# A change to a kernel

A Trainium2 kernel in raw Bass for eight cores. Each change is traced through the code before it is run; then its result is given, and at the end why.

## The inputs

From the reference program:

~~~python
kernel_name = 'mk_seq_postln_d1_jaxref_1024_5d4c30'
~~~

The reference program's inputs, by name, type and shape, before any split over the cores:

~~~text
L0_attn_hidden_states: float32 [16, 2048, 1024]
L0_attn_ln1_g: float32 [1024]
L0_attn_ln1_b: float32 [1024]
L0_attn_wq: float32 [1024, 1024]
L0_attn_bq: float32 [1024]
L0_attn_wk: float32 [1024, 1024]
L0_attn_bk: float32 [1024]
L0_attn_wv: float32 [1024, 1024]
L0_attn_bv: float32 [1024]
L0_attn_wproj: float32 [1024, 1024]
L0_attn_bproj: float32 [1024]
L0_attn_ln2_g: float32 [1024]
L0_attn_ln2_b: float32 [1024]
L0_attn_w1: float32 [1024, 4096]
L0_attn_b1: float32 [4096]
L0_attn_w2: float32 [4096, 1024]
L0_attn_b2: float32 [1024]
L0_ffn_router_w: float32 [8, 1024]
L0_ffn_Wg: float32 [8, 2816, 1024]
L0_ffn_Wu: float32 [8, 2816, 1024]
L0_ffn_Wd: float32 [8, 1024, 2816]
~~~

## The kernel

This version passes the check below. Parts that the changes do not touch are left out, as marked.

~~~python
import numpy as np
import ml_dtypes
from contextlib import ExitStack
import concourse.bass as bass
import concourse.mybir as mybir
from concourse.bass_utils import run_bass_kernel_spmd
from concourse.bass import IndirectOffsetOnAxis
from concourse.alu_op_type import AluOpType as ALU
F32 = mybir.dt.float32
BF16 = mybir.dt.bfloat16
I32 = mybir.dt.int32
U32 = mybir.dt.uint32
AF = mybir.ActivationFunctionType
AX = mybir.AxisListType
HID = 1024
HD = 64
EPS = 1e-5
E_EXP = 8
I_MOE = 2816
I_FFN = 4096
KB = 1024
TB = 128
SKIP = float(1 << 22)
NW1, NW2 = 4, 2
NWC = NW1 + NW2
def windows_for(S):
    return [(max(0, i - 128), min(S, i + 384)) for i in range(0, S, 256)]
def alpha_table(S):
    wins = windows_for(S)
    nw = len(wins)
    al = np.arange(256, dtype=np.float64) / 255.0
    row = np.zeros(512 * nw, dtype=np.float64)
    for w, (start, end) in enumerate(wins):
        L = end - start
        ov = 0 if w == 0 else 256
# ... lines 36 to 43 left out
    row = np.concatenate([row[0:1024], row[512 * (nw - 1):]])
    out = np.broadcast_to(row.astype(np.float32), (128, 1536))
    return np.ascontiguousarray(out.astype(ml_dtypes.bfloat16))
def build_program(S=2048, NSEQ=2):
    nc = bass.Bass("TRN2", target_bir_lowering=False)
    NT = S // 128
    NFB = NSEQ * S // 512
    wins = windows_for(S)
    NW = len(wins)
    NTOK = NSEQ * S
    NTA = NTOK // 128
    NBLK = 2 * NTOK // TB + E_EXP - 1
    INFO_ROWS = E_EXP * NTOK + NBLK * TB
# ... lines 57 to 62 left out
    wq = din("wq", [HID, HID], F32)
# ... lines 64 to 73 left out
    d_alpha = din("c_alpha", [128, 1536], BF16)
    d_sel = din("c_sel", [128, 32 * 128], BF16)
# ... lines 76 to 93 left out
    info_hbm = nc.dram_tensor("info_hbm", [INFO_ROWS, 4], I32, kind="Internal").ap()
# ... lines 95 to 98 left out
    with ctx:
        base = (nc.sbuf_base + 31) // 32 * 32
        def place(name, shape, dtype, offset):
            return nc.alloc_sbuf_tensor_at(name, list(shape), dtype, offset=base + offset)
        def sem(name):
            return ctx.enter_context(nc.semaphore(name))
        PB = 200 * KB
        ident = place("ident", [128, 128], BF16, PB)
        ones = place("ones", [128, 128], BF16, PB + 256)
# ... lines 108 to 111 left out
        spot = {"at": PB + 960}
        def small(name, width, dtype):
            at = spot["at"]
            spot["at"] = at + (width * (2 if dtype is BF16 else 4) + 31) // 32 * 32
            return place(name, [128, width], dtype, at)
        c_ln1 = small("c_ln1", 16, F32)
        mx = small("mx", 48, F32)
        nm = [small(f"nm{b}", 128, BF16) for b in range(2)]
# ... lines 120 to 141 left out
        rowi = [small(f"rowi{b}", 8, I32) for b in range(2)]
        info_o = [small(f"info_o{b}", 32, I32) for b in range(2)]
        info_g = [small(f"info_g{b}", 4, I32) for b in range(4)]
# ... lines 145 to 158 left out
        same = small("same", 72, F32)
        wbs = small("wbs", 72, F32)
        wbd = small("wbd", 72, F32)
        vidx = small("vidx", 72, I32)
        W1 = 32 * KB
        xnT = place("xnT", [128, 8 * S], BF16, 0)
# ... lines 165 to 184 stand in the diff
        c_bproj = place("bproj", [128, HID], F32, W1 + 20 * KB)
        c_b2c = place("b2c", [128, HID], F32, W1 + 24 * KB)
        c_pb2 = place("pb2", [128, HID], F32, W1 + 28 * KB)
        xbA = [place(f"xbA{b}", [128, HID], F32, W1 + 32 * KB + b * 4 * KB) for b in range(2)]
        w1s = place("w1s", [128, 8 * I_FFN], BF16, 0)
        w2s = place("w2s", [128, 32 * HID], BF16, 64 * KB)
        h1T = place("h1T", [128, 32 * 512], BF16, 128 * KB)
        xn2T = place("xn2T", [128, 8 * 512], BF16, 160 * KB)
        xn2 = [place(f"xn2{b}", [128, HID], BF16, 168 * KB + b * 2 * KB) for b in range(2)]
        o_in = [place(f"o_in{b}", [128, HID], BF16, 172 * KB + b * 2 * KB) for b in range(4)]
        rt = [place(f"rt{b}", [128, HID], F32, 180 * KB + b * 4 * KB) for b in range(3)]
        x1b = [place(f"x1b{b}", [128, HID], BF16, 192 * KB + b * 2 * KB) for b in range(2)]
        x1T = [place(f"x1T{b}", [128, HID], BF16, 196 * KB + b * 2 * KB) for b in range(2)]
        wup = [place(f"wup{c}", [128, 11264], BF16, c * 22 * KB) for c in range(NW1)]
        wdn = [place(f"wdn{c}", [128, 11264], BF16, (88 + c * 22) * KB) for c in range(NW2)]
        xgt = [place(f"xgt{b}", [128, HID], BF16, 132 * KB + b * 2 * KB) for b in range(2)]
        xgT = [place(f"xgT{b}", [128, HID], BF16, 136 * KB + b * 2 * KB) for b in range(2)]
# ... lines 202 to 204 left out
        rg = [place(f"rg{b}", [128, HID], F32, 156 * KB + b * 4 * KB) for b in range(2)]
        outb = [place(f"outb{b}", [128, HID], F32, 164 * KB + b * 4 * KB) for b in range(2)]
        widx = place("widx", [128, NBLK * NWC], I32, 172 * KB)
# ... lines 208 to 210 left out
        pp = [ctx.enter_context(nc.psum_tensor(f"pp{i}", [128, 1024], F32)) for i in range(4)]
        psb = [pp[i // 2][:, 512 * (i % 2):512 * (i % 2) + 512] for i in range(8)]
        pbT = psb[7].bitcast(BF16)
        pbX = [psb[6].bitcast(BF16), pbT]
        pbL = psb[3].bitcast(BF16)
# ... lines 216 to 221 left out
        s_bv = sem("bv_in")
# ... lines 223 to 227 left out
        s_e0 = sem("ln1_transpose_out")
        s_w = [sem(f"w_in{b}") for b in range(2)]
        s_qkmm = sem("qkv_mm")
        s_qkev = sem("qk_out")
        s_vev = sem("v_out")
        s_mxm = sem("row_scores_mm")
        s_mxr = sem("row_max")
        s_nm = sem("row_max_tile")
        s_mtr = sem("row_max_transposed")
        s_mte = sem("row_max_out")
        s_ac = sem("att_const_in")
# ... lines 239 to 245 stand in the diff
        s_xu = [sem(f"xu_in{b}") for b in range(2)]
        s_pmm = sem("proj_mm")
        s_pev = sem("proj_out")
        s_pst = [sem(f"proj_stored{b}") for b in range(2)]
        s_w1 = [sem(f"w1_in{c}") for c in range(8)]
# ... lines 251 to 298 left out
        def stage_end(eng, who):
            n = stages["n"].get(who, 0) + 1
            stages["n"][who] = n
            eng.drain().then_inc(s_stage, 1)
            eng.wait_ge(s_stage, 5 * n)
# ... lines 304 to 316 stand in the diff
                                 (c_b1, d_b1), (c_tri, d_tri), (c_iota, d_iota), (c_ln2, d_ln2), (c_ln1, d_ln1)):
                    sp.dma_start(out=dst[:], in_=src).then_inc(s_const, 16)
            for tt in range(NT):
                n = s * NT + tt
# ... lines 321 to 331 stand in the diff
                b = n % 2
                v.wait_ge(*x_in(n))
                for h in range(2):
                    v.bn_stats(bst1[:, 6 * h:6 * h + 6], x0t[n % 3][:, 512 * h:512 * h + 512])
                v.drain()
                v.bn_aggr(mv1[b][:], bst1[:])
                v.drain()
                v.tensor_scalar(var1[b][:], mv1[b][:, 1:2], EPS, None, ALU.add).then_inc(s_var1, 1)
            def norm(tt):
                n = s * NT + tt
                b = n % 2
                v.wait_ge(s_rs1, n + 1)
                if n >= 2:
                    v.wait_ge(s_t0, n - 1)
                v.tensor_scalar(xn1[b][:], x0t[n % 3][:], mv1[b][:, 0:1], rs1[b][:],
                                ALU.subtract, ALU.mult).then_inc(s_xn1, 1)
# ... lines 348 to 354 stand in the diff
                    return
                for part in range(0 if j else 1, 3 if j < NKV - 1 else 2):
# ... lines 357 to 383 stand in the diff
                for b in range(2):
                    v.memset(nm[b][:], 0.0)
            stats(0)
            for tt in range(4):
# ... lines 388 to 394 stand in the diff
                    stats(4 * tb + 4 + i // 4)
                if tb < 3 and i % 4 == 2:
# ... lines 397 to 406 stand in the diff
                n = s * NT + tt
                a.wait_ge(s_t0, n + 1)
                for kk in range(8):
                    lo = S * kk + 128 * tt
                    i = a.activation(xnT[:, lo:lo + 128], pbL[:, 128 * kk:128 * kk + 128], AF.Identity,
                                     bias=c_ln1[:, 8 + kk:9 + kk], scale=c_ln1[:, kk:kk + 1])
                i.then_inc(s_e0, 1)
            def row_max_out(t):
                n = s * NT + t
                a.wait_ge(s_mtr, n + 1)
                a.activation(mT[:, 128 * t:128 * t + 128], pbL[:, 0:128], AF.Copy).then_inc(s_mte, 1)
            if s == 0:
                a.wait_ge(s_zero, 1)
                a.dma_start(out=info_hbm.rearrange("(p n) f -> p (n f)", p=128), in_=skipt[:]).then_inc(s_zst, 16)
# ... lines 421 to 423 left out
            for G in range(96):
                tb, i = G // 16, G % 16
                if G < 64:
                    dst, bias = (qT, c_bq) if i < 8 else (kT, c_bk)
                    j = i % 8
# ... lines 429 to 492 stand in the diff
            if s == 0:
                t.wait_ge(s_const, 16 * 9)
            for tt in range(4):
                ln1_rows(tt)
            for G in range(96):
                tb, i, pk = G // 16, G % 16, G % 3
                if i == 0 and tb < 4:
                    t.wait_ge(s_e0, s * NT + 4 * tb + 4)
                if G == 0:
                    t.wait_ge(s_w[0], 16 * (2 * s + 1))
                if G == 8:
                    t.wait_ge(s_w[1], 16 * (s + 1))
                if G == 64:
                    t.wait_ge(s_w[0], 16 * (2 * s + 2))
                if G >= 67:
# ... lines 508 to 516 stand in the diff
                        m = t.matmul(psb[pk], wb[:, 1024 * kk + 128 * j:1024 * kk + 128 * j + 128],
                                     xnT[:, S * kk + 512 * tb:S * kk + 512 * tb + 512],
                                     start=(kk == 0), stop=(kk == 7))
                    else:
                        tt, ob = (G - 64) // 2, G % 2
                        m = t.matmul(psb[pk], xnT[:, S * kk + 128 * tt:S * kk + 128 * tt + 128],
                                     wbuf[0][:, 1024 * kk + 512 * ob:1024 * kk + 512 * ob + 512],
# ... lines 524 to 537 stand in the diff
        tiles_to = np.concatenate([[0], np.cumsum([ktiles[w] for w, hp in units])]).astype(int).tolist()
        NS = tiles_to[-1]
        def sp_att(sp, s):
            pass
        w_up2, wub2, w_dn2, wdb2 = (w.rearrange("r (a c) -> (r a) c", c=512).rearrange("(q a) c -> q (a c)", a=4)
                                    for w in (w_up, wub_hbm, w_dn, wdb_hbm))
        NCU, NCD = E_EXP * NW1 * 11 // 2, E_EXP * NW2 * 11 // 2
        w12 = [(w1b_hbm.rearrange("r (a c) -> (r a) c", c=2048), w1.rearrange("r (a c) -> (r a) c", c=2048)),
# ... lines 546 to 553 stand in the diff
                g.wait_ge(s_cv[i % 4], 16 * (i // 4))
            if i < NCF:
                (dst, src), r = w12[i // 16], 128 * (i % 16)
            elif i < NCF + NCU:
                dst, src, r = wub2, w_up2, 128 * (i - NCF)
            else:
                dst, src, r = wdb2, w_dn2, 128 * (i - NCF - NCU)
            g.dma_start(out=dst[r:r + 128, :], in_=src[r:r + 128, :]).then_inc(s_cv[i % 4], 16)
        def pool_att(g, s):
            g.dma_start(out=wbufP[:].rearrange("p (kk o) -> p kk o", kk=8),
# ... lines 564 to 575 stand in the diff
                    k = 128 * (16 * (w % 2) + 2 * hp + r)
                    t.matmul(dst[:, 512 * r:512 * r + L], c_sel[64 * r:64 * r + 64, k:k + 128],
                             mT[64 * r:64 * r + 64, start:end], start=True, stop=False)
                for r in range(2):
# ... lines 580 to 585 stand in the diff
                L, n = end - start, s * NU + u
                if kt == 0 and n >= 2:
# ... lines 588 to 613 stand in the diff
                n = s * NU + u
                b = n % 2
                if step == 0:
# ... lines 617 to 624 stand in the diff
            for u, (w, hp) in enumerate(units):
                L, n = wins[w][1] - wins[w][0], s * NU + u
                for kt in range(ktiles[w]):
                    m = s * NS + tiles_to[u] + kt
                    if kt == 0 and n >= 2:
                        a.wait_ge(s_av, n - 1)
                    a.wait_ge(s_sc, m + 1)
                    a.activation(ex[n % 2][kt][:].rearrange("p (r q) -> p r q", r=2)[:, :, 0:L],
                                 pp[m % 2][:].rearrange("p (r q) -> p r q", r=2)[:, :, 0:L], AF.Exp,
# ... lines 634 to 645 stand in the diff
                v.wait_ge(s_wr, n + 1)
# ... lines 647 to 662 stand in the diff
            for tt in range(NT):
                b, n = tt % 2, s * NT + tt
                sp.wait_ge(s_pev, 2 * n + 2)
                sp.dma_start(out=base_hbm[128 * n:128 * n + 128, :], in_=base_t[b][:]).then_inc(s_pst[b], 16)
                sp.dma_start(out=o_hbm[128 * n:128 * n + 128, :], in_=o_bf[b][:]).then_inc(s_pst[b], 16)
            for b in range(2):
                sp.wait_ge(s_pst[b], 32 * (s + 1) * NT // 2)
        def act_proj(a, s):
            for tt in range(NT):
                if tt >= 2:
                    a.wait_ge(s_pev, s * 2 * NT + 2 * (tt - 1))
                a.dma_start(out=x0t2[tt % 2][:], in_=x[s, 128 * tt:128 * tt + 128, :]).then_inc(s_xu[tt % 2], 16)
# ... lines 675 to 685 stand in the diff
                    pk = (g + 1) % 2
                    lo, hi = 512 * ob, 512 * ob + 512
                    v.wait_ge(s_pmm, s * 2 * NT + g + 1)
                    if ob == 0 and s * NT + tt >= 2:
                        v.wait_ge(s_pst[b], 32 * (s * NT // 2 + tt // 2))
# ... lines 691 to 696 stand in the diff
                tt, ob, pk = g // 2, g % 2, (g + 1) % 2
                if g >= 2:
                    t.wait_ge(s_pev, s * 2 * NT + g - 1)
                for kk in range(8):
                    i = t.matmul(psb[pk][:], ctxT[:, S * kk + 128 * tt:S * kk + 128 * tt + 128],
                                 wbufP[:, 1024 * kk + 512 * ob:1024 * kk + 512 * ob + 512],
                                 start=(kk == 0), stop=(kk == 7))
                i.then_inc(s_pmm, 1)
        def sp_ffn(sp):
            def o_rows(k):
                for ti in range(4):
                    n = 4 * k + ti
                    if k:
                        sp.wait_ge(s_xn, n - 3)
                    sp.dma_start(out=o_in[ti][:], in_=o_hbm[128 * n:128 * n + 128, :]).then_inc(s_oin[ti], 16)
            def base_rows(n):
                if n >= 3:
                    sp.wait_ge(s_rst[n % 3], 16 * (n // 3))
                    sp.wait_ge(s_x1b, n - 2)
                sp.dma_start(out=rt[n % 3][:], in_=base_hbm[128 * n:128 * n + 128, :]).then_inc(s_bs[n % 3], 16)
# ... lines 717 to 719 left out
            for k in range(NFB):
                if k + 1 < NFB:
                    o_rows(k + 1)
                for ti in range(4):
                    n = 4 * k + ti
                    sp.wait_ge(s_x1, n + 1)
                    sp.dma_start(out=r_hbm[128 * n:128 * n + 128, :], in_=rt[n % 3][:]).then_inc(s_rst[n % 3], 16)
                    sp.wait_ge(s_x1b, n + 1)
                    sp.dma_start(out=xb_hbm[128 * n:128 * n + 128, :], in_=x1b[n % 2][:]).then_inc(s_xst[n % 2], 16)
                    if n + 3 < NTA:
                        base_rows(n + 3)
            for b in range(3):
                sp.wait_ge(s_rst[b], 16 * ((NTA + 2 - b) // 3))
            for b in range(2):
                sp.wait_ge(s_xst[b], 16 * NTA // 2)
        def act_ffn(a):
# ... lines 736 to 744 left out
            for k in range(NFB):
                for ii in range(32):
                    a.wait_ge(s_f1, 32 * k + ii + 1)
                    a.activation(h1T[:, 512 * ii:512 * ii + 512], psb[(40 * k + ii) % 4][:], AF.Gelu,
# ... lines 749 to 755 left out
        pbY = psb[6][:].bitcast(BF16)
        def pe_ffn(t):
            def ln2_rows(n):
# ... lines 759 to 761 left out
                for j in range(8):
                    i = t.transpose(pbT[:, 128 * j:128 * j + 128], xn2[n % 2][:, 128 * j:128 * j + 128], ident[:])
# ... lines 764 to 779 left out
            def rank(k):
# ... lines 781 to 784 left out
                t.matmul(psb[4][:, 32:64], ones[:], maskb[:], start=True, stop=True).then_inc(s_rk, 1)
# ... lines 786 to 829 left out
        def dve_ffn(v):
            def stats2(k):
# ... lines 832 to 839 left out
                v.tensor_scalar(var2[:], mv2[:].rearrange("p (t f) -> p t f", f=2)[:, :, 1], EPS, None,
                                ALU.add).then_inc(s_var2, 1)
            def norm2(n):
# ... lines 843 to 846 left out
                v.tensor_scalar(xn2[n % 2][:], o_in[ti][:], mv2[:, 2 * ti:2 * ti + 1], rs2[:, ti:ti + 1],
                                ALU.subtract, ALU.mult).then_inc(s_xn, 1)
# ... lines 849 to 855 left out
            def ffn_out(k, gi):
# ... lines 857 to 861 left out
                v.tensor_tensor(ap, psb[(40 * k + 32 + gi) % 4][:], ap, ALU.add).then_inc(s_f2ev, 1)
                v.drain()
                v.bn_stats(bst[:, 6 * h:6 * h + 6], ap)
            def ln3(n):
# ... lines 866 to 869 left out
                v.tensor_scalar(var_e[b][:], mv[b][:, 1:2], EPS, None, ALU.add).then_inc(s_var3, 1)
                v.wait_ge(s_rs3, n + 1)
                v.tensor_scalar(rt[n % 3][:], rt[n % 3][:], mv[b][:, 0:1], rst[b][:],
                                ALU.subtract, ALU.mult).then_inc(s_x1, 1)
# ... lines 874 to 882 left out
            def route(k):
# ... lines 884 to 889 left out
                v.tensor_copy(lg4[:], psb[5][:, 0:32]).then_inc(s_lgc, 1)
# ... lines 891 to 908 left out
                v.tensor_tensor(maskb[:].rearrange("p (t e) -> p t e", t=4), ohv[:, :, 0, :], ohv[:, :, 1, :],
                                ALU.add).then_inc(s_rmk, 1)
# ... lines 911 to 923 left out
                for ti in range(4):
                    dst = bases[:, 8 * ti + 8:8 * ti + 16] if ti < 3 else base8[:]
# ... lines 926 to 1048 left out
        def pool_moe(g, bc_info, bc_wu, bc_wd, bc_tok):
# ... lines 1050 to 1053 left out
            def down_in(b, c):
                at = NWC * b + NW1 + c
# ... lines 1056 to 1121 left out
        def pe_moe(t):
# ... lines 1123 to 1140 left out
            for b in range(NBLK):
                xT = xgT[b % 2]
                t.wait_ge(s_te, 7 * b if b else 1)
                for c in range(NG):
# ... lines 1145 to 1147 left out
                    for kk in range(8):
                        piece, at = (8 * c + kk) // NU8, (8 * c + kk) % NU8
# ... lines 1150 to 1175 left out
        def act_moe(a):
            def x_rows(b):
                m = 7 * b - 1 if b else 0
                a.wait_ge(s_xtr, b + 1)
                a.activation(xgT[b % 2][:], pbX[m % 2], AF.Copy).then_inc(s_te, 1)
            def h_rows(b, j):
# ... lines 1182 to 1184 left out
                a.activation(hT[:, 512 * j:512 * j + w], pbX[m % 2][:, 0:w], AF.Copy).then_inc(s_te, 1)
# ... lines 1186 to 1201 left out
        def dve_moe(v):
            def finish(b):
                v.wait_ge(s_rstd, b + 1)
                if b >= 2:
                    v.wait_ge(s_ysc[b % 2], 16 * (b // 2))
                v.tensor_scalar(outb[b % 2][:], rg[b % 2][:], mv[b % 2][:, 0:1], rst[b % 2][:],
                                ALU.subtract, ALU.mult).then_inc(s_ob, 1)
            for b in range(NBLK):
                for j in range(6):
                    if j == 2 and b:
                        finish(b - 1)
                    n = 6 * b + j
                    w = 512 if j < 5 else 256
                    ups = psb[(NG * b + 2 * j + 1) % 4][:, 0:512] if j < 5 else psb[(NG * b + 10) % 4][:, 256:512]
                    v.wait_ge(s_silu, n + 1)
                    v.wait_ge(s_p1, NG * b + min(2 * j + 2, NG))
                    v.tensor_tensor(h_tm[:, 512 * j:512 * j + w], silu_t[n % 2][:, 0:w], ups,
                                    ALU.mult).then_inc(s_h, 1)
                v.wait_ge(s_rg[b % 2], 16 * (b // 2 + 1))
                for half in range(2):
                    ap = rg[b % 2][:, 512 * half:512 * half + 512]
                    v.wait_ge(s_dn, 2 * b + half + 1)
                    v.scalar_tensor_tensor(ap, psb[4 + half][:], info_g[b % 4][:, 3:4].bitcast(F32), ap,
                                           ALU.mult, ALU.add).then_inc(s_dev, 1)
# ... lines 1226 to 1230 left out
                v.tensor_scalar(var_e[b % 2][:], mv[b % 2][:, 1:2], EPS, None, ALU.add).then_inc(s_var, 1)
            finish(NBLK - 1)
        block = ctx.enter_context(nc.Block())
        @block.tensor
        def pe_program(t):
            with nc.allow_low_precision(reason="bf16 operands per problem tolerance"):
                for s in range(NSEQ):
# ... lines 1238 to 1247 left out
        def act_program(a):
            with nc.allow_low_precision(reason="bf16 operands per problem tolerance"):
                for s in range(NSEQ):
# ... lines 1251 to 1260 left out
        def dve_program(v):
            with nc.allow_low_precision(reason="bf16 operands per problem tolerance"):
                for s in range(NSEQ):
# ... lines 1264 to 1274 left out
        def pool_program(g):
            bc_info = g.to_reg(INFO_ROWS - 1)
            bc_wu = g.to_reg(E_EXP * NW1 * 128 - 1)
            bc_wd = g.to_reg(E_EXP * NW2 * 128 - 1)
            bc_tok = g.to_reg(NTOK - 1)
            for s in range(NSEQ):
                pool_qkv(g, s)
# ... lines 1282 to 1287 stand in the diff
            pool_moe(g, bc_info, bc_wu, bc_wd, bc_tok)
        @block.sync
        def sp_program(sp):
            for s in range(NSEQ):
                sp_qkv(sp, s)
                stage_end(sp, "sp")
                sp_att(sp, s)
                stage_end(sp, "sp")
                sp_proj(sp, s)
                stage_end(sp, "sp")
            sp_ffn(sp)
            stage_end(sp, "sp")
# ... lines 1300 to 1306 left out
def iota_table(ntok):
# ... lines 1308 to 1314 left out
    t[:, 152:216] = np.tril(np.ones((8, 8), np.float32)).reshape(1, 64)
# ... lines 1316 to 1333 left out
def _prep_inputs(kw, shard_x, w_up, w_dn):
    bf = ml_dtypes.bfloat16
    rep = lambda a: np.ascontiguousarray(
        np.broadcast_to(np.asarray(a, np.float32), (128, a.shape[-1])))
    S = shard_x.shape[1]
    m = {
        "x": np.ascontiguousarray(shard_x, dtype=np.float32),
        "wq": np.ascontiguousarray(kw["L0_attn_wq"], np.float32),
# ... lines 1342 to 1350 left out
        "c_ones": np.ones((128, 128), dtype=np.float32).astype(bf),
        "c_alpha": alpha_table(S),
        "c_sel": sel_table(),
# ... lines 1354 to 1357 left out
        "c_bv": rep(kw["L0_attn_bv"]),
# ... lines 1359 to 1370 left out
def kernel(**kw):
    x_full = np.asarray(kw["L0_attn_hidden_states"], np.float32)
    B, S, _ = x_full.shape
# ... lines 1374 to 1380 left out
~~~

## The check

Each version is built for the chip and then run in the instruction-level simulator with its race detector on. The run must end, and the outputs must be finite and agree with the reference within bounds. A version can fail by a data race, a semaphore race, a deadlock, NaN or inf, wrong values, a read of memory that it has not written, or a refusal by the build. The simulator fills memory that was never written with NaN and refuses most reads of bytes that still belong to an earlier tile.

## Change 1, to the kernel above

~~~diff
--- before.py
+++ after.py
@@ -165,20 +165,20 @@
         ctxT = place("ctx", [128, 8 * S], BF16, 0)
         qT = place("qT", [128, 8 * S], BF16, W1)
         kT = place("kT", [128, 8 * S], BF16, W1 + 32 * KB)
-        v_aug = place("v_aug", [128, NT * 1536], BF16, 96 * KB)
-        wbuf = [place(f"wbuf{b}", [128, 8 * 1024], BF16, 144 * KB + b * 16 * KB) for b in range(2)]
-        skipt = place("skipt", [128, INFO_ROWS * 4 // 128], I32, 144 * KB)
-        x0t = [place(f"x0t{b}", [128, HID], F32, 176 * KB + b * 4 * KB) for b in range(3)]
-        xn1 = [place(f"xn1{b}", [128, HID], BF16, 188 * KB + b * 2 * KB) for b in range(2)]
-        c_bv = place("bv", [128, HID], F32, 192 * KB)
-        mT = place("mT", [128, S], BF16, 196 * KB)
-        ex = [[place(f"ex{b}{kt}", [128, 1024], BF16, (144 + 8 * b + 2 * kt) * KB) for kt in range(4)]
+        v_tm = place("v_tm", [128, NT * 1024], BF16, 96 * KB)
+        wbuf = [place(f"wbuf{b}", [128, 8 * 1024], BF16, 128 * KB + b * 16 * KB) for b in range(2)]
+        skipt = place("skipt", [128, INFO_ROWS * 4 // 128], I32, 128 * KB)
+        ex = [[place(f"ex{b}{kt}", [128, 1024], BF16, (128 + 8 * b + 2 * kt) * KB) for kt in range(4)]
               for b in range(2)]
-        c_sel = place("sel_row", [128, 32 * 128], BF16, 160 * KB)
-        c_alpha = place("alpha", [128, 1536], BF16, 168 * KB)
-        tmp256 = [place(f"tmp{b}", [128, 256], BF16, 171 * KB + b * 512) for b in range(2)]
-        rec = [place(f"rec{b}", [128, 512], F32, 172 * KB + b * 2 * KB) for b in range(2)]
-        wbufP = place("wbufP", [128, 8 * 1024], BF16, 176 * KB)
+        wbufP = place("wbufP", [128, 8 * 1024], BF16, 144 * KB)
+        x0t = [place(f"x0t{b}", [128, HID], F32, 160 * KB + b * 4 * KB) for b in range(3)]
+        xn1 = [place(f"xn1{b}", [128, HID], BF16, 172 * KB + b * 2 * KB) for b in range(2)]
+        c_bv = place("bv", [128, HID], F32, 176 * KB)
+        mT = place("mT", [128, S], BF16, 180 * KB)
+        c_sel = place("sel_row", [128, 32 * 128], BF16, 184 * KB)
+        c_alpha = place("alpha", [128, 1536], BF16, 192 * KB)
+        tmp256 = [place(f"tmp{b}", [128, 256], BF16, 195 * KB + b * 512) for b in range(2)]
+        rec = [place(f"rec{b}", [128, 512], F32, 196 * KB + b * 2 * KB) for b in range(2)]
         base_t = [place(f"base{b}", [128, HID], F32, W1 + b * 4 * KB) for b in range(2)]
         o_bf = [place(f"obf{b}", [128, HID], BF16, W1 + 8 * KB + b * 2 * KB) for b in range(2)]
         x0t2 = [place(f"x0u{b}", [128, HID], F32, W1 + 12 * KB + b * 4 * KB) for b in range(2)]
@@ -239,7 +239,10 @@
         s_sc = sem("score_mm")
         s_ex = sem("exp_out")
         s_av = sem("value_mm")
+        s_ln = sem("den_read")
         s_wr = sem("den_inverse")
+        s_xa = sem("x_plus_bproj")
+        s_rr = sem("right_scores_even")
         s_ctx = sem("ctx_read")
         s_wp = sem("wproj_in")
         s_pc = sem("proj_const_in")
@@ -304,13 +307,11 @@
         def key_block(j):
             return max(0, 256 * j - 128), min(S, 256 * j + 128)
         NKV = S // 256 + 1
-        NF = 16 * NT
+        TQ = 9
+        NPQ = 8 * TQ
+        NFS = 2 * NPQ + 24 * (NT - 1 - TQ) + 16
         def x_in(n):
             return s_x0[n % 3], 16 * (n // 3 + 1)
-        def fills(G):
-            if G < 32:
-                return (0, 0) if G < 16 else (G - 16, G - 15)
-            return min(NF, 16 + 4 * (G - 32)), min(NF, 20 + 4 * (G - 32))
         def sp_qkv(sp, s):
             if s == 0:
                 for dst, src in ((ident, d_ident), (ones, d_ones), (c_bq, d_bq), (c_bk, d_bk),
@@ -321,11 +322,24 @@
                 if n >= 3:
                     sp.wait_ge(s_xn1, n - 2)
                 sp.dma_start(out=x0t[n % 3][:], in_=x[s, 128 * tt:128 * tt + 128, :]).then_inc(s_x0[n % 3], 16)
-                if tt == 3:
+                if s == 0 and tt == 3:
                     sp.dma_start(out=c_bv[:], in_=d_bv).then_inc(s_bv, 16)
-            sp.wait_ge(s_qkmm, s * 96 + 64)
-            sp.dma_start(out=c_sel[:], in_=d_sel).then_inc(s_ac, 16)
-            sp.dma_start(out=c_alpha[:], in_=d_alpha).then_inc(s_ac, 16)
+            if s == 0:
+                sp.dma_start(out=c_sel[:], in_=d_sel).then_inc(s_ac, 16)
+                sp.dma_start(out=c_alpha[:], in_=d_alpha).then_inc(s_ac, 16)
+        def row_max_tile(v, s, t):
+            n, j = s * NT + t, (t + 1) // 2
+            parts = mx[:].rearrange("p (h b) -> p h b", b=3)
+            dst = nm[n % 2][:].rearrange("p (r a h) -> p r a h", r=2, a=4)
+            if n >= 2:
+                v.wait_ge(s_mtr, n - 1)
+            v.drain()
+            for part in range(0 if j else 1, 2 if j < NKV - 1 else 1):
+                i = v.tensor_tensor(dst[:, :, (j - 1 + part) % 2, :],
+                                    parts[:, :, part].unsqueeze(1).broadcast_to([128, 2, 16]),
+                                    parts[:, :, part + 1].unsqueeze(1).broadcast_to([128, 2, 16]), ALU.max)
+            i.then_inc(s_nm, 1)
+            v.drain()
         def dve_qkv(v, s):
             def stats(tt):
                 n = s * NT + tt
@@ -348,7 +362,7 @@
             def row_max(f):
                 t, h = f // 16, f % 16
                 j = (t + 1) // 2
-                v.wait_ge(s_mxm, s * NF + f + 1)
+                v.wait_ge(s_mxm, s * NFS + f + 1)
                 if 2 <= j <= NKV - 3:
                     v.tensor_reduce(mx[:, 3 * h:3 * h + 3], pp[2 + f % 2][:, 0:768].rearrange("p (b k) -> p b k", b=3),
                                     AX.X, ALU.max).then_inc(s_mxr, 1)
@@ -357,27 +371,11 @@
                     lo, hi = (e - (256 * j - 384) for e in key_block(j - 1 + part))
                     i = v.tensor_reduce(mx[:, 3 * h + part:3 * h + part + 1], pp[2 + f % 2][:, lo:hi], AX.X, ALU.max)
                 i.then_inc(s_mxr, 1)
-            def row_max_tile(t):
-                n, j = s * NT + t, (t + 1) // 2
-                parts = mx[:].rearrange("p (h b) -> p h b", b=3)
-                dst = nm[n % 2][:].rearrange("p (r a h) -> p r a h", r=2, a=4)
-                if n >= 2:
-                    v.wait_ge(s_mtr, n - 1)
-                v.drain()
-                for part in range(0 if j else 1, 2 if j < NKV - 1 else 1):
-                    i = v.tensor_tensor(dst[:, :, (j - 1 + part) % 2, :],
-                                        parts[:, :, part].unsqueeze(1).broadcast_to([128, 2, 16]),
-                                        parts[:, :, part + 1].unsqueeze(1).broadcast_to([128, 2, 16]), ALU.max)
-                i.then_inc(s_nm, 1)
-                v.drain()
             def v_out(g):
                 tt, ob = g // 2, g % 2
-                dst = v_aug[:, 1536 * tt + 768 * ob:1536 * tt + 768 * ob + 768]
                 v.wait_ge(s_qkmm, s * 96 + 64 + g + 1)
-                v.tensor_tensor(dst.rearrange("p (h a d) -> p h a d", h=4, a=3)[:, :, 0:3:2, :],
-                                psb[(64 + g) % 3].rearrange("p (h a d) -> p h a d", h=4, a=2),
-                                c_bv[:, 512 * ob:512 * ob + 512].rearrange("p (h a d) -> p h a d", h=4, a=2),
-                                ALU.add).then_inc(s_vev, 1)
+                v.tensor_tensor(v_tm[:, 1024 * tt + 512 * ob:1024 * tt + 512 * ob + 512], psb[(64 + g) % 3],
+                                c_bv[:, 512 * ob:512 * ob + 512], ALU.add).then_inc(s_vev, 1)
             if s == 0:
                 v.memset(half_neg[:], -0.5)
                 v.memset(skipt[:], int(SKIP)).then_inc(s_zero, 1)
@@ -388,7 +386,7 @@
                 if tt < 3:
                     stats(tt + 1)
                 norm(tt)
-            v.wait_ge(s_bv, 16 * (s + 1))
+            v.wait_ge(s_bv, 16)
             for G in range(96):
                 tb, i = G // 16, G % 16
                 if tb < 3 and i % 4 == 0:
@@ -397,10 +395,12 @@
                     norm(4 * tb + 4 + i // 4)
                 if G > 64:
                     v_out(G - 65)
-                for f in range(*fills(G)):
-                    row_max(f)
-                    if f % 16 == 15:
-                        row_max_tile(f // 16)
+                if G >= 24:
+                    P = G - 24
+                    row_max(2 * P)
+                    row_max(2 * P + 1)
+                    if P % 8 == 7:
+                        row_max_tile(v, s, P // 8)
             v_out(31)
         def act_qkv(a, s):
             def ln1_out(tt):
@@ -429,64 +429,58 @@
                     a.wait_ge(s_qkmm, s * 96 + G + 1)
                     a.activation(dst[:, S * j + 512 * tb:S * j + 512 * tb + 512], psb[G % 3], AF.Identity,
                                  bias=bias[:, j:j + 1]).then_inc(s_qkev, 1)
+                if G >= 35 and G % 8 == 3:
+                    row_max_out((G - 35) // 8)
                 if tb < 3 and i % 4 == 3:
                     ln1_out(4 * tb + 4 + i // 4)
-                if G >= 34 and G % 4 == 2 and (G - 34) // 4 < NT - 1:
-                    row_max_out((G - 34) // 4)
-            row_max_out(NT - 1)
+            row_max_out(TQ - 1)
         def pool_qkv(g, s):
+            def w_in(b, src):
+                g.dma_start(out=wbuf[b][:].rearrange("p (kk o) -> p kk o", kk=8),
+                            in_=src.rearrange("(kk p) o -> p kk o", p=128)).then_inc(s_w[b], 16)
             if s == 0:
                 g.dma_start(out=c_rt[:].rearrange("p (kk e) -> p kk e", kk=8),
                             in_=router_t.rearrange("(kk p) e -> p kk e", p=128)).then_inc(s_rt, 16)
                 g.wait_ge(s_zst, 16)
-            def w_in(b, src):
-                g.dma_start(out=wbuf[b][:].rearrange("p (kk o) -> p kk o", kk=8),
-                            in_=src.rearrange("(kk p) o -> p kk o", p=128)).then_inc(s_w[b], 16)
-            w_in(0, wq)
+            if s == 0:
+                w_in(0, wq)
             w_in(1, wk)
-            c = s * (NCQ + NCA)
             for tt in range(NT):
                 n = s * NT + tt
                 g.wait_ge(s_var1, n + 1)
                 g.tensor_tensor(rs1[n % 2][:], var1[n % 2][:], half_neg[:, 0:1], ALU.pow).then_inc(s_rs1, 1)
-                if s == 0 and tt == 3:
-                    g.memset(v_aug[:].rearrange("p (h a d) -> p h a d", a=3, d=64)[:, :, 1, :], 1.0)
-                if tt >= 4:
-                    for i in range(3):
-                        convert(g, c + 3 * (tt - 4) + i)
             g.wait_ge(s_qkmm, s * 96 + 56)
             w_in(0, wv)
-            for i in range(3 * (NT - 4), NCQ):
-                convert(g, c + i)
+            for i in range(NCQ):
+                convert(g, s * (NCQ + NCA) + i)
         def pe_qkv(t, s):
             def ln1_rows(tt):
                 n = s * NT + tt
                 t.wait_ge(s_xn1, n + 1)
                 if n:
                     t.wait_ge(s_e0, n)
-                if s * NT + max(0, tt - 11):
-                    t.wait_ge(s_mte, s * NT + max(0, tt - 11))
+                if tt >= 12:
+                    t.wait_ge(s_mte, s * NT + (tt - 10) // 2)
                 for j in range(8):
                     i = t.transpose(pbL[:, 128 * j:128 * j + 128], xn1[n % 2][:, 128 * j:128 * j + 128], ident[:])
                 i.then_inc(s_t0, 1)
-            def row_scores(f):
-                tt, h = f // 16, f % 16
-                j, r, c0, dst = (tt + 1) // 2, 64 * (h % 2), S * (h // 2), pp[2 + f % 2]
-                n = s * NF + f
-                if n >= 2:
-                    t.wait_ge(s_mxr, n - 1)
+            def row_scores(P):
+                tt, c0 = P // 8, S * (P % 8)
+                j, n = (tt + 1) // 2, s * NFS + 2 * P
+                if P:
+                    t.wait_ge(s_mxr, n)
                 first, at = max(0, 256 * j - 384), 256 * j - 384
-                mid, last = min(S, 256 * j + 128), min(S, 256 * j + 384)
-                i = t.matmul(dst[:, first - at:mid - at], qT[r:r + 64, c0 + 128 * tt:c0 + 128 * tt + 128],
+                mid, last = 256 * j + 128, 256 * j + 384
+                for r in (0, 64):
+                    t.matmul(pp[2 + r // 64][:, first - at:512], qT[r:r + 64, c0 + 128 * tt:c0 + 128 * tt + 128],
                              kT[r:r + 64, c0 + first:c0 + mid], start=True, stop=True)
-                if j < NKV - 1:
-                    i = t.matmul(dst[:, 512:512 + last - mid], qT[r:r + 64, c0 + 128 * tt:c0 + 128 * tt + 128],
-                                 kT[r:r + 64, c0 + mid:c0 + last], start=True, stop=True)
-                i.then_inc(s_mxm, 1)
+                for r in (0, 64):
+                    t.matmul(pp[2 + r // 64][:, 512:768], qT[r:r + 64, c0 + 128 * tt:c0 + 128 * tt + 128],
+                             kT[r:r + 64, c0 + mid:c0 + last], start=True, stop=True).then_inc(s_mxm, 1)
             def row_max_rows(tt):
                 n = s * NT + tt
                 t.wait_ge(s_nm, n + 1)
-                t.wait_ge(s_e0, s * NT + min(NT, tt + 12))
+                t.wait_ge(s_e0, s * NT + min(NT, 2 * tt + 12))
                 if n:
                     t.wait_ge(s_mte, n)
                 t.transpose(pbL[:, 0:128], nm[n % 2][:], ident[:]).then_inc(s_mtr, 1)
@@ -508,9 +502,8 @@
                     t.wait_ge(s_vev, s * 32 + G - 66)
                 elif G >= 3:
                     t.wait_ge(s_qkev, s * 64 + G - 2)
-                f, fend = fills(G)
-                if f < fend and G % 16 == 0:
-                    t.wait_ge(s_qkev, s * 64 + min(64, G))
+                if G in (24, 32, 64):
+                    t.wait_ge(s_qkev, s * 64 + G // 24 * 16)
                 for kk in range(8):
                     if G < 64:
                         wb, j = wbuf[i // 8], i % 8
@@ -524,14 +517,13 @@
                                      start=(kk == 0), stop=(kk == 7))
                     if kk == 7:
                         m.then_inc(s_qkmm, 1)
-                    if kk % 2 and f < fend:
-                        if f >= 16 and f % 16 == 8:
-                            row_max_rows(f // 16 - 1)
-                        row_scores(f)
-                        f += 1
+                    if kk == 3 and G >= 24:
+                        if G >= 35 and G % 8 == 3:
+                            row_max_rows((G - 35) // 8)
+                        row_scores(G - 24)
                 if tb < 3 and i % 4 == 3:
                     ln1_rows(4 * tb + 4 + i // 4)
-            row_max_rows(NT - 1)
+            row_max_rows(TQ - 1)
         units = [(w, hp) for w in range(NW) for hp in range(8)]
         NU = len(units)
         ktiles = [(end - start) // 128 for start, end in wins]
@@ -546,8 +538,8 @@
                (w2b_hbm.rearrange("(q a) c -> q (a c)", a=2), w2.rearrange("(q a) c -> q (a c)", a=2))]
         NCF = 32
         NCV = NCF + NCU + NCD
-        NCF3 = 3
-        NCQ = 46
+        NCF3 = 4
+        NCQ = 24
         NCA = (NCV - NCF3 * NTA) // NSEQ - NCQ
         def convert(g, i):
             if i >= 4:
@@ -564,12 +556,56 @@
                         in_=wproj.rearrange("(kk p) o -> p kk o", p=128)).then_inc(s_wp, 16)
             for i in range(NCA):
                 convert(g, s * (NCQ + NCA) + NCQ + i)
+        NSL = 25 * (NT - 1 - TQ) + 17
+        def first_slot(u):
+            return min(NSL, 3 * u if u < 8 else 4 * u - 8 if u < 24 else 3 * u + 16)
+        def slot(u, kt):
+            i = first_slot(u) + kt
+            if i >= first_slot(u + 1):
+                return None
+            t = min(NT - 1, TQ + i // 25)
+            k = i - 25 * (t - TQ)
+            if k == (24 if t < NT - 1 else 16):
+                return t, 8, 0
+            return (t, k // 3, k % 3) if t < NT - 1 else (t, k // 2, k % 2)
+        def slot_fills(t, hp, step):
+            return 2 * NPQ + 24 * (t - TQ) + (3 if t < NT - 1 else 2) * hp + step
+        pbF = psb[7]
         def pe_att(t, s):
+            def row_slot(tt, hp, step):
+                n = s * NT + tt
+                if hp == 8:
+                    t.wait_ge(s_nm, n + 1)
+                    t.transpose(pbF.bitcast(BF16)[:, 0:128], nm[n % 2][:], ident[:]).then_inc(s_mtr, 1)
+                    return
+                j, c0 = (tt + 1) // 2, S * hp
+                at, mid = 256 * j - 384, min(S, 256 * j + 128)
+                if step < 2:
+                    r = 64 * step
+                    t.wait_ge(s_mxr, s * NFS + slot_fills(tt, hp, step))
+                    if hp == 0 and step == 0:
+                        t.wait_ge(s_mte, n)
+                    t.matmul(pbF[:, 0:mid - at], qT[r:r + 64, c0 + 128 * tt:c0 + 128 * tt + 128],
+                             kT[r:r + 64, c0 + at:c0 + mid], start=True, stop=True).then_inc(s_mxm, 1)
+                else:
+                    t.wait_ge(s_rr, 8 * (s * (NT - 1 - TQ) + tt - TQ) + hp + 1)
+                    right(tt, hp, 64).then_inc(s_mxm, 1)
+            def right(tt, hp, r):
+                j, c0 = (tt + 1) // 2, S * hp
+                mid, last = 256 * j + 128, min(S, 256 * j + 384)
+                return t.matmul(pbF[:, 4 * r:4 * r + last - mid], qT[r:r + 64, c0 + 128 * tt:c0 + 128 * tt + 128],
+                                kT[r:r + 64, c0 + mid:c0 + last], start=True, stop=True)
+            def right_even(tt, hp):
+                t.wait_ge(s_mxr, s * NFS + slot_fills(tt, hp, 2))
+                right(tt, hp, 0).then_inc(s_rr, 1)
             def scores(u, kt):
                 w, hp = units[u]
                 start, end = wins[w]
                 L, c0, n = end - start, S * hp + start, s * NS + tiles_to[u] + kt
                 dst = pp[n % 2]
+                row = slot(u, kt)
+                if row and row[1] < 8 and row[2] == 2:
+                    right_even(row[0], row[1])
                 if n >= 2:
                     t.wait_ge(s_ex, n - 1)
                 for r in range(2):
@@ -580,6 +616,8 @@
                     i = t.matmul(dst[:, 512 * r:512 * r + L], kT[64 * r:64 * r + 64, c0 + 128 * kt:c0 + 128 * kt + 128],
                                  qT[64 * r:64 * r + 64, c0:c0 + L], start=False, stop=True)
                 i.then_inc(s_sc, 1)
+                if row:
+                    row_slot(*row)
             def values(u, kt):
                 w, hp = units[u]
                 start, end = wins[w]
@@ -588,26 +626,44 @@
                     t.wait_ge(s_ctx, n - 1)
                 t.wait_ge(s_ex, s * NS + tiles_to[u] + kt + 1)
                 for r in range(2):
-                    at = 1536 * (start // 128 + kt) + 192 * hp + 64 * r
-                    i = t.matmul(pp[2 + n % 2][:, 512 * r:512 * r + L], v_aug[:, at:at + 128],
-                                 ex[n % 2][kt][:, 512 * r:512 * r + L], start=(kt == 0), stop=(kt == ktiles[w] - 1))
+                    at = 1024 * (start // 128 + kt) + 128 * hp + 64 * r
+                    t.matmul(psb[4 + n % 2][64 * r:64 * r + 64, 0:L], v_tm[:, at:at + 64],
+                             ex[n % 2][kt][:, 512 * r:512 * r + L], start=(kt == 0), stop=(kt == ktiles[w] - 1),
+                             tile_position=(0, 64 * r))
+            def sums(u, kt):
+                w, hp = units[u]
+                L, n = wins[w][1] - wins[w][0], s * NU + u
+                if kt == 0 and n:
+                    t.wait_ge(s_ln, n)
+                for r in range(2):
+                    i = t.matmul(psb[6][64 * r:64 * r + 64, 0:L], ones[:, 0:64], ex[n % 2][kt][:, 512 * r:512 * r + L],
+                                 start=(kt == 0), stop=(kt == ktiles[w] - 1), tile_position=(0, 64 * r))
                 if kt == ktiles[w] - 1:
                     i.then_inc(s_av, 1)
-            t.wait_ge(s_ac, 32 * (s + 1))
+            t.wait_ge(s_ac, 32)
             for u, (w, hp) in enumerate(units):
-                before = ktiles[units[u - 1][0]] if u else 0
+                done = ktiles[units[u - 1][0]] if u else 0
+                if hp == 0 and w >= 4:
+                    t.wait_ge(s_mte, s * NT + min(NT, 2 * w + 3))
                 scores(u, 0)
                 scores(u, 1)
-                for kt in range(min(2, before)):
+                for kt in range(min(2, done)):
                     values(u - 1, kt)
-                for kt in range(2, ktiles[w]):
-                    scores(u, kt)
-                    if kt < before:
-                        values(u - 1, kt)
-                for kt in range(ktiles[w], before):
-                    values(u - 1, kt)
+                scores(u, 2)
+                for kt in range(min(2, done)):
+                    sums(u - 1, kt)
+                if done > 2:
+                    values(u - 1, 2)
+                if ktiles[w] > 3:
+                    scores(u, 3)
+                if done > 2:
+                    sums(u - 1, 2)
+                if done > 3:
+                    values(u - 1, 3)
+                    sums(u - 1, 3)
             for kt in range(ktiles[units[-1][0]]):
                 values(NU - 1, kt)
+                sums(NU - 1, kt)
         def act_att(a, s):
             def inverse(u, step):
                 L = wins[units[u][0]][1] - wins[units[u][0]][0]
@@ -617,8 +673,7 @@
                     a.wait_ge(s_av, n + 1)
                     if n >= 2:
                         a.wait_ge(s_ctx, n - 1)
-                    a.activation(rec[b][0:64, 0:L], pp[2 + b][64:128, 0:L], AF.Ln)
-                    a.activation(rec[b][64:128, 0:L], pp[2 + b][0:64, 512:512 + L], AF.Ln)
+                    a.activation(rec[b][:, 0:L], psb[6][:, 0:L], AF.Ln).then_inc(s_ln, 1)
                 else:
                     a.drain()
                     a.activation(rec[b][:, 0:L], rec[b][:, 0:L], AF.Exp, scale=-1.0).then_inc(s_wr, 1)
@@ -634,12 +689,37 @@
                                  scale=scale).then_inc(s_ex, 1)
                     if u >= 2 and kt < 2:
                         inverse(u - 2, kt)
+                    row = slot(u, kt)
+                    if row and row[1] == 8:
+                        a.wait_ge(s_mtr, s * NT + row[0] + 1)
+                        a.activation(mT[:, 128 * row[0]:128 * row[0] + 128], pbF.bitcast(BF16)[:, 0:128],
+                                     AF.Copy).then_inc(s_mte, 1)
             for u in (NU - 2, NU - 1):
                 inverse(u, 0)
                 inverse(u, 1)
         def dve_att(v, s):
-            v.wait_ge(s_ac, 32 * (s + 1))
-            for u, (w, hp) in enumerate(units):
+            def row_max(t, hp, step):
+                if hp == 8:
+                    return
+                j = (t + 1) // 2
+                heads = mx[:].rearrange("p (h b) -> p h b", b=3)
+                v.wait_ge(s_mxm, s * NFS + slot_fills(t, hp, step) + 1)
+                if step < 2:
+                    h, w = 2 * hp + step, min(S, 256 * j + 128) - 256 * j + 128
+                    if w == 256:
+                        i = v.tensor_reduce(heads[:, h, 0:2], pbF.rearrange("p (b k) -> p b k", b=2), AX.X, ALU.max)
+                    else:
+                        v.tensor_reduce(mx[:, 3 * h:3 * h + 1], pbF[:, 0:256], AX.X, ALU.max)
+                        i = v.tensor_reduce(mx[:, 3 * h + 1:3 * h + 2], pbF[:, 256:256 + w], AX.X, ALU.max)
+                else:
+                    w = min(S, 256 * j + 384) - 256 * j - 128
+                    i = v.tensor_reduce(heads[:, 2 * hp:2 * hp + 2, 2],
+                                        pbF.rearrange("p (b k) -> p b k", b=2)[:, :, 0:w], AX.X, ALU.max)
+                i.then_inc(s_mxr, 1)
+                if hp == 7 and step == (2 if t < NT - 1 else 1):
+                    row_max_tile(v, s, t)
+            def finish(u):
+                w, hp = units[u]
                 start, end = wins[w]
                 L, ov, n = end - start, 0 if w == 0 else 256, s * NU + u
                 b, al, cc = n % 2, 512 * (0 if w == 0 else 1 if w < NW - 1 else 2), S * hp + start
@@ -647,16 +727,21 @@
                 v.tensor_tensor(rec[b][:, 0:L], rec[b][:, 0:L], c_alpha[:, al:al + L], ALU.mult)
                 v.drain()
                 if w:
-                    for r in (0, 64):
-                        v.tensor_tensor(tmp256[b][r:r + 64, :], pp[2 + b][r:r + 64, 8 * r:8 * r + 256],
-                                        rec[b][r:r + 64, 0:256], ALU.mult)
-                for r in (0, 64):
-                    i = v.tensor_tensor(ctxT[r:r + 64, cc + ov:cc + L], pp[2 + b][r:r + 64, 8 * r + ov:8 * r + L],
-                                        rec[b][r:r + 64, ov:L], ALU.mult)
-                i.then_inc(s_ctx, 1)
+                    v.tensor_tensor(tmp256[b][:], psb[4 + b][:, 0:256], rec[b][:, 0:256], ALU.mult)
+                v.tensor_tensor(ctxT[:, cc + ov:cc + L], psb[4 + b][:, ov:L], rec[b][:, ov:L],
+                                ALU.mult).then_inc(s_ctx, 1)
                 if w:
                     v.drain()
                     v.tensor_tensor(ctxT[:, cc:cc + 256], ctxT[:, cc:cc + 256], tmp256[b][:], ALU.add)
+            v.wait_ge(s_ac, 32)
+            for u, (w, hp) in enumerate(units):
+                for kt in range(ktiles[w]):
+                    if slot(u, kt):
+                        row_max(*slot(u, kt))
+                    if kt == 1 and u >= 2:
+                        finish(u - 2)
+            finish(NU - 2)
+            finish(NU - 1)
         def sp_proj(sp, s):
             sp.dma_start(out=c_bproj[:], in_=d_bproj).then_inc(s_pc, 16)
             sp.dma_start(out=c_b2c[:], in_=d_b2).then_inc(s_pc, 16)
@@ -675,11 +760,11 @@
         def dve_proj(v, s):
             v.wait_ge(s_pc, 32 * (s + 1))
             v.tensor_add(c_pb2[:], c_bproj[:], c_b2c[:])
+            v.drain()
             for tt in range(NT):
                 b = tt % 2
                 v.wait_ge(s_xu[b], 16 * (s * NT // 2 + tt // 2 + 1))
-                v.tensor_add(xbA[b][:], x0t2[b][:], c_bproj[:])
-                v.drain()
+                v.wait_ge(s_xa, s * NT + tt + 1)
                 v.scalar_tensor_tensor(x0t2[b][:], x0t2[b][:], 2.0, c_pb2[:], ALU.mult, ALU.add)
                 for ob in range(2):
                     g = 2 * tt + ob
@@ -691,6 +776,17 @@
                     v.drain()
                     v.tensor_tensor(base_t[b][:, lo:hi], psb[pk][:], x0t2[b][:, lo:hi], ALU.add)
                     v.tensor_tensor(o_bf[b][:, lo:hi], psb[pk][:], xbA[b][:, lo:hi], ALU.add).then_inc(s_pev, 1)
+        def pool_proj(g, s):
+            if s + 1 < NSEQ:
+                g.dma_start(out=wbuf[0][:].rearrange("p (kk o) -> p kk o", kk=8),
+                            in_=wq.rearrange("(kk p) o -> p kk o", p=128)).then_inc(s_w[0], 16)
+            g.wait_ge(s_pc, 32 * (s + 1))
+            for tt in range(NT):
+                b = tt % 2
+                g.wait_ge(s_xu[b], 16 * (s * NT // 2 + tt // 2 + 1))
+                if tt >= 2:
+                    g.wait_ge(s_pev, s * 2 * NT + 2 * (tt - 1))
+                g.tensor_tensor(xbA[b][:], x0t2[b][:], c_bproj[:], ALU.add).then_inc(s_xa, 1)
         def pe_proj(t, s):
             t.wait_ge(s_wp, 16 * (s + 1))
             for g in range(2 * NT):
@@ -1282,6 +1378,7 @@
                 stage_end(g, "pool")
                 pool_att(g, s)
                 stage_end(g, "pool")
+                pool_proj(g, s)
                 stage_end(g, "pool")
             pool_ffn(g, bc_info)
             stage_end(g, "pool")
~~~

### Trace

**1. Hunks in order.**
- Layout: `v_tm` 96–128 KB, `wbuf` 128–160, `ex` 128–144, `wbufP` 144–160, `x0t` 160–172, `xn1` 172–176, `c_bv` 176–180, `mT` 180–184, `c_sel` 184–192, `c_alpha` 192–195, `tmp256` 195–196, `rec` 196–200.
- Semaphores `s_ln`, `s_xa`, `s_rr` are added.
- `fills`/`NF` give way to `TQ`=9, `NPQ`=72 and `NFS`.
- `sp_qkv` loads `c_bv`, `c_sel` and `c_alpha` only at s=0.
- `row_max_tile` is hoisted. QKV handles row tiles 0–8 in banks 4–7.
- `pool_qkv` drops the ones memset and moves the `wq` load and the converts.
- Attention handles row tiles 9–15 in bank 7, values in banks 4/5 and sums in bank 6. `finish` lags two units.
- `pool_proj` is new: it prefetches `wq` and forms `xbA`.

**2. Constants.** S=2048 gives NT=16, NW=8, `ktiles` 3,4,4,4,4,4,4,3, NU=64, NS=240. `NFS` = 144+24·6+16 = 304. `NSL` = 167. Converts: NCV = 32+176+88 = 296; NCA = (296−128)/2−24 = 60; 2·84+4·32 = 296. The FFN loop that uses `NCF3` is left out.

**3. SBUF aliases.** `skipt` is 41856·4/128 = 1308 words, 5232 bytes, at 128 KB, inside `wbuf[0]`. `g.wait_ge(s_zst, 16)` still precedes `w_in(0, wq)`. `wbufP` covers `wbuf[1]` and loads only in the attention stage, after a barrier that follows a `drain` on every engine. The s=1 `wq` prefetch covers `ex`, whose readers ended with attention. Do the once-loaded `c_bv`, `c_sel` and `c_alpha` survive into s=1? Proj buffers start at 32 KB and `xbA` ends at 72 KB; nothing printed for the two sequences reaches 176–195 KB except these tensors and `mT`. The last byte, 200 KB, equals `PB`.

**4. Weight counts.** `s_w[0]`: wq 16, wv 32, prefetch 48, wv 64. The waits are 16·(2s+1) = 16, 48 and 16·(2s+2) = 32, 64. `w_in(0, wv)` waits for `s_qkmm` 56, after the last q group G=55. `s_w[1]` runs 16, 32.

**5. QKV row scores: are the q/k columns evacuated?** The special wait at G=32 is only 32//24·16 = 16, yet tile 1 needs keys to 640, from group 24+h. The general `t.wait_ge(s_qkev, s * 64 + G - 2)` gives 30+h at G=32+h, against 25+h needed. Tile 5 at G=64 needs token block 2 (count 48) and gets 62. By G=66 the wait is 64, so later tiles are covered.

Shapes: j=0 writes 384:512 from keys 0:128; j=1 writes 128:512 from 0:384; j=4 writes 0:512 from 640:1152 and 512:768 from 1152:1408. The r=0 and r=64 row tiles go to banks 4/5 and 6/7 respectively, so no two row tiles share a bank, and the next P waits `s_mxr` ≥ 2P.

**6. Bank 3 in QKV.** `row_max_rows(0)` at G=35 waits `s_e0` ≥ 12, then `ln1_rows(12)` waits `s_mte` ≥ (12−10)//2 = 1. At G=43 tile 1 waits 14, and `ln1_rows(14)` waits 2. ScalarE runs `row_max_out` then `ln1_out` in the same order. DVE completes `s_nm` for tile 0 at its G=31, before PE asks at 35. Tile 8 finishes at G=95 and is transposed after the loop. The dropped s=1 wait on `s_mte` for early `ln1_rows` is replaced by the stage barriers.

**7. Slot schedule.** `first_slot`: u=7→21, 8→24, 23→84, 24→88, 32→112, 48→160, 50→166, then 167. Tile 9 is slots 0–24; tile 15 is 150–166, with k=16 its transpose. Window 4 needs tiles 7–10, wait 11; tile 10 ended at slot 49. Window 5 needs 13, window 6 needs 15 (tile 14 ends at slot 149, before 160), window 7 needs 16 (slot 166, u=50). These match `min(NT, 2*w+3)`, and each transpose precedes its wait.

**8. Bank 7: can two row tiles write it at once?** The Trainium skill's PSUM page says different row tiles may not access one bank together. Step 0 (r=0) and step 1 (r=64) are separated by `t.wait_ge(s_mxr, s * NFS + slot_fills(...))`, which needs the preceding reduction. `right_even` waits for both reductions; `right(..., 64)` then waits `s_rr`, whose target is 1 at tile 9 hp 0, 48 at tile 14 hp 7, and 49 at s=1. The second start clears written bits but not the first half's data, and neither half accumulates.

The transpose waits `s_nm`, which follows the last reduction; the next tile's first fill waits `s_mte` ≥ n. Tile 14: right width 128, read as `[:, :, 0:w]` with w=128. Tile 15: 384 columns, reduced as 0:256 and 256:384. Every column read was written.

**9. Values and sums.** Column tiles at 0 and 64 write disjoint quadrants of one bank with K=128, so their starts clear separate zero regions; the PSUM page allows column tiles one bank. `tile_position=(0, 64 * r)` agrees with the output partition. `ones[:, 0:64]` puts each head's denominator on the same partitions as its values, so the reciprocal needs no crossing. Bank 6 reuse: `t.wait_ge(s_ln, n)`. Bank 4/5 reuse: `s_ctx` ≥ n−1. `ex` reuse: ScalarE waits `s_av` ≥ n−1, raised by the final sums after all values; matmuls complete in order.

**10. Does the lag deadlock?** At unit u, PE `values(u-1,0)` needs `finish(u-3)`, DVE's u−1/kt=1. `sums(u-1,0)` needs Ln of u−2, done by ScalarE after exp(u,0), whose scores are already issued. `scores(u,3)` may need DVE's row (u,2), which follows `finish(u-2)`; that needs the inverse after exp(u,1), also already fed. At an hp=8 slot ScalarE waits for the PE transpose, which needs only the preceding DVE slot and inverses already issued. Tail: `sums(63,0)` needs `s_ln` 63 from inverse(62,0), after ScalarE's loop; inverse(63) needs `s_ctx` 62 from `finish(61)` at u=63. No cycle appears.

**11. DVE hazards.** `row_max_tile` drains before reading `mx` and after. `finish` drains after the alpha multiply and before the add. `rec[b]` reuse by Ln waits `s_ctx` ≥ n−1. Only one PSUM input is used per tensor_tensor.

**12. Projection.** GpSimd's operands are all SBUF. It waits `s_pc`, `s_xu`, and `s_pev` 2(tt−1) before overwriting `xbA`. DVE waits `s_xa` before modifying `x0t2` in place, and the drain before the PSUM adds remains. The moved drain covers `c_pb2`.

**13. Weighing.** The riskiest access is the shared bank 7; `t.wait_ge(s_mxr, ...)` and `s_rr` close it. Left-out users of removed names and the builder's handling of `tile_position` remain unseen. No printed line shows a fault, so a pass is forecast.

Verdict before the run: it passes the check (chance of passing: 85 in 100).

### Result

The version passed the check. It also gave the right result on a Trainium2 chip.

## Why change 1 passed

A near version failed with a data race:

~~~text
RaceCondition: Single-core race (core 0)
READ(pb2_145) without proper synchronization with prior op WRITE(pb2_145) which is DVE instruction #787, but this READ is only synchronized with DVE instructions through #786.
Prior Instruction I-36023 : DVE TensorTensor out=[dt.float32@pb2_145_set:[[1024, 128], [1, 1024]]] in=[dt.float32@bproj_143_set:[[1024, 128], [1, 1024]], dt.float32@b2c_144_set:[[1024, 128], [1, 1024]]] op=AluOpType.add 
[cut]
~~~

From that version to this one:

~~~diff
--- before.py
+++ after.py
@@ -761,4 +761,5 @@
             v.wait_ge(s_pc, 32 * (s + 1))
             v.tensor_add(c_pb2[:], c_bproj[:], c_b2c[:])
+            v.drain()
             for tt in range(NT):
                 b = tt % 2
~~~

The place where the near version broke is `c_pb2` in `dve_proj`. VectorE writes it with `v.tensor_add(c_pb2[:], c_bproj[:], c_b2c[:])` and next reads it in `v.scalar_tensor_tensor(x0t2[b][:], x0t2[b][:], 2.0, c_pb2[:], ALU.mult, ALU.add)`. In the earlier kernel the in-loop `v.drain()` after the `xbA` add separated the two. The change moves that add to GpSimd and takes the drain out with it. The waits left between them, on `s_xu` (a DMA) and `s_xa` (GpSimd), say nothing about VectorE's own write. The new `v.drain()` before the loop restores the order.

The near version lacks exactly that line. Its message names the write, I-36023, the TensorTensor add into `pb2`, as DVE #787, and says the read is ordered only through #786. The reader is cut off; it is likely the first `scalar_tensor_tensor`.

The Trainium skill's VectorE page gives the rule: program order and the automatic pipeline flush do not make a same-engine read-after-write safe. Its PSUM page says a drain instruction waits for the engine to go fully idle. The message enforces the same rule. The near version on a chip: not run.

Bank 7, shared by row tiles in attention, is held by the `s_mxr`, `s_rr` and `s_mte` waits.

The trace in hindsight. The forecast was right. Step 12 decided it, with "The moved drain covers c_pb2", the very line the near version lacks, though it spent only one clause there and step 13 ranked bank 7 as riskier. The simulator pass settles two doubts of step 13 for the checker: the build takes the matmuls with `tile_position`, and the left-out lines hold no use of a removed name that fails. The chip run gave the right result as well. Steps 2 and 13 left the unseen `NCF3` loop and other left-out lines open, and said so.

To carry over. When an instruction moves to another engine and takes its drain with it, list every earlier write on the old engine that the drain also covered, and check that each still has a drain or a wait tied to that write before its first read. Waits on a DMA or on the other engine that are not tied to the old engine's own write do not order it.
